# A change to a kernel

A Trainium2 kernel in raw Bass. Each change is traced through the code before it is run; then its result is given, and at the end why.

## The inputs

From the reference program:

~~~python
kernel_name = 'mk_dlrm_tower_d1_rec_r8_7b6139'
~~~

The reference program's inputs, by name, type and shape:

~~~text
dense_ctx: float32 [512, 16]
ids: int32 [512, 39]
tbl_0: float32 [12500, 16]
tbl_1: float32 [1250, 16]
tbl_2: float32 [1250, 16]
tbl_3: float32 [1250, 16]
tbl_4: float32 [1250, 16]
tbl_5: float32 [1250, 16]
tbl_6: float32 [125000, 16]
tbl_7: float32 [1000, 16]
tbl_8: float32 [1250, 16]
tbl_9: float32 [12500, 16]
tbl_10: float32 [1250, 16]
tbl_11: float32 [125000, 16]
tbl_12: float32 [1000, 16]
tbl_13: float32 [125000, 16]
tbl_14: float32 [1000, 16]
tbl_15: float32 [12500, 16]
tbl_16: float32 [12500, 16]
tbl_17: float32 [125000, 16]
tbl_18: float32 [1000, 16]
tbl_19: float32 [125000, 16]
tbl_20: float32 [1250, 16]
tbl_21: float32 [1250, 16]
tbl_22: float32 [1000, 16]
tbl_23: float32 [1000, 16]
tbl_24: float32 [125000, 16]
tbl_25: float32 [12500, 16]
tbl_26: float32 [125000, 16]
tbl_27: float32 [12500, 16]
tbl_28: float32 [1250, 16]
tbl_29: float32 [125000, 16]
tbl_30: float32 [1250, 16]
tbl_31: float32 [12500, 16]
tbl_32: float32 [125000, 16]
tbl_33: float32 [1250, 16]
tbl_34: float32 [125000, 16]
tbl_35: float32 [125000, 16]
tbl_36: float32 [1250, 16]
tbl_37: float32 [1000, 16]
tbl_38: float32 [125000, 16]
W_top1: float32 [400, 512]
b_top1: float32 [512]
W_top2: float32 [512, 256]
b_top2: float32 [256]
W_top3: float32 [256, 1]
L0_rec_W0: float32 [128, 1521]
L0_rec_b0: float32 [128]
L0_rec_W1: float32 [128, 4992]
L0_rec_b1: float32 [128]
L0_rec_W2: float32 [128, 4992]
L0_rec_b2: float32 [128]
~~~

## The kernel

This version passes the check below. Parts that the changes do not touch are left out, as marked.

~~~python
from contextlib import ExitStack
import concourse.bass as bass
from concourse import mybir
F32 = mybir.dt.float32
F32R = mybir.dt.float32r
I32 = mybir.dt.int32
U32 = mybir.dt.uint32
ALU = mybir.AluOpType
ACT = mybir.ActivationFunctionType
AX = mybir.AxisListType
P = 128
B, NF, D, H = 512, 39, 16, 128
CH = B // P
SPC = 4
STEPS = CH * SPC
N = B * D // STEPS
BS = N // D
JL, KL = 8, 16
NJ = 5
NK0 = 3
NK1 = H // KL
ROWS_X0 = NK0 * KL
JLAST = NF - (NJ - 1) * JL
GB = P // D
GRP = N // P
NG = NF + 1
L0_TILES = [(0, 0, 0), (1, 0, 0), (0, 1, 1), (1, 1, 1), (2, 1, 0), (3, 1, 0), (4, 0, 1), (4, 1, 1), (4, 2, 0)]
L0_UNITS = [(0, 2), (2, 2), (4, 2), (6, 2), (8, 1)]
SPLIT_J = (0, 2, 3)
L1_UNITS = [(J, K) for half in (0, 4) for K in (half, half + 2) for J in range(NJ)]
HALF = len(L1_UNITS) // 2
UNITS = ([("L1", u) for u in L1_UNITS[:HALF]] + [("L0", u) for u in L0_UNITS] +
         [("L1", u) for u in L1_UNITS[HALF:]])
NU = len(UNITS)
L0_AT = HALF
L0_END = HALF + len(L0_UNITS)
def is_split(i):
    kind, u = UNITS[i]
    return kind == "L1" and u[0] in SPLIT_J
SPLIT_PER_STEP = sum(is_split(i) for i in range(NU))
WHOLE_PER_STEP = NU - SPLIT_PER_STEP
RING_W = 4
RING_S = 3
assert SPC * SPLIT_PER_STEP % RING_S == 0 and SPC * WHOLE_PER_STEP % RING_W == 0
class Step:
    def __init__(self, c, q, has_next=True):
        self.c, self.q, self.has_next = c, q, has_next
        self.static = isinstance(c, int)
    def count(self, per_step, const):
        return self.c * (SPC * per_step) + (per_step * self.q + const)
    def units(self):
        if self.q == -1 and self.static and self.c == 0:
            return list(range(L0_AT, L0_END))
        if not self.has_next:
            return list(range(L0_AT)) + list(range(L0_END, NU))
        return list(range(NU))
    def place(self, i, split):
        before = sum(is_split(u) == split for u in self.units() if u < i)
        if self.q == -1:
            return before, before
        per = SPLIT_PER_STEP if split else WHOLE_PER_STEP
        const = before + sum(is_split(u) == split for u in range(L0_AT, L0_END))
        return self.count(per, const), per * self.q + const
    def done(self, i, split):
        per = SPLIT_PER_STEP if split else WHOLE_PER_STEP
        first = sum(is_split(u) == split for u in range(L0_AT, L0_END))
        upto = sum(is_split(u) == split for u in self.units() if u <= i)
        if self.q == -1:
            return upto
        return self.count(per, first + upto)
def wait(eng, sem, value):
    if isinstance(value, int) and value <= 0:
        return
    eng.wait_ge(sem, value)
def build(nc, dense_ctx, ids, tables, w_top1, b_top1, w_top2, b_top2, w_top3, w0, b0, w1, b1, w2, b2,
          ident_in, mask_in, out):
    ctx = ExitStack()
    with ctx:
        def sb(name, shape, dt=F32):
            return ctx.enter_context(nc.sbuf_tensor(name, shape, dt))
        def ps(name):
            return ctx.enter_context(nc.psum_tensor(name, [P, 512], F32))
        def sem(name):
            return ctx.enter_context(nc.semaphore(name))
        x0_dram = nc.dram_tensor("x0_scratch", [ROWS_X0, B * D], F32).ap()
        x1_dram = nc.dram_tensor("x1_scratch", [STEPS, H, N], F32).ap()
        l1_tiles = [(J, K + m) for (J, K) in L1_UNITS for m in range(2)]
        l1_split = [t for t in l1_tiles if t[0] in SPLIT_J]
        l1_whole = [t for t in l1_tiles if t[0] not in SPLIT_J]
        w1_head = sb("w1_head", [P, len(l1_split), H], F32R)
        w1_tail = sb("w1_tail", [P, len(l1_split), H], F32R)
        w1_whole = sb("w1_whole", [P, len(l1_whole), H])
        w0_tiles = sb("w0_tiles", [P, len(L0_TILES), H])
        w2_tiles = sb("w2_tiles", [P, NF, H])
        ident = sb("ident", [P, P])
        mask = sb("mask", [P, GB])
        bias = sb("bias", [P, 3])
        bias16 = sb("bias16", [P, 1])
        bias_top = sb("bias_top", [P, 6])
        wt3 = sb("wt3", [P, 2])
        dense = sb("dense", [P, CH, 16])
        dense_t = sb("dense_t", [16, B])
        g_sum = sb("g_sum", [P, NG, P])
        raw = g_sum[:, 0:NF, :].rearrange("p a b -> p (a b)")
        rep_j = sb("rep_j", [P, 2, NJ, N])
# ... lines 106 to 123 left out
        z0 = sb("z0", [P, B])
        z1 = sb("z1", [P, B])
        z2 = sb("z2", [P, B])
        wt1 = rep_j[:, 0, 0:4, :]
        wt2 = rep_k[:].rearrange("p a n -> p (a n)")[:, 0:4 * 256].rearrange("p (t m) -> p t m", t=4)
        h1 = rep_x1[:, 0:4, :]
        h2 = rep_x1[:, 4:6, :]
        y_sb = sb("y_sb", [1, B])
        acc1 = [ps("acc1_even"), ps("acc1_odd")]
        acc0 = ps("acc0")
        turn_x2_ps = ps("turn_x2")
        turn_x0 = ps("turn_x0")
        g_ps = [ps("g_even"), ps("g_odd")]
        z2_ps = ps("z2_ps")
        ld_const, ld_w0, ld_w1, ld_w2, ld_top = sem("ld_const"), sem("ld_w0"), sem("ld_w1"), sem("ld_w2"), sem("ld_top")
        ld_dense = sem("ld_dense")
        ld_idx, gathered = sem("ld_idx"), sem("gathered")
        x0_stored, x1_stored = sem("x0_stored"), sem("x1_stored")
        ld_rep_j, ld_rep_k, ld_x1_a, ld_x1_b = sem("ld_rep_j"), sem("ld_rep_k"), sem("ld_x1_a"), sem("ld_x1_b")
        out_stored = sem("out_stored")
        sp_passed, pe_passed, pool_passed = sem("sp_passed"), sem("pe_passed"), sem("pool_passed")
        w0_staged, w0_zeroed, w_turned, w_copied, w_tailed = (sem("w0_staged"), sem("w0_zeroed"), sem("w_turned"),
# ... lines 146 to 148 left out
        full_ready, head_ready, tail_ready, split_used = (sem("full_ready"), sem("head_ready"), sem("tail_ready"),
                                                          sem("split_used"))
        x1_made, x2_made, z0_made = sem("x1_made"), sem("x2_made"), sem("z0_made")
# ... lines 152 to 154 left out
        g_summed, g_made, z1_made, z2_summed, z2_made = (sem("g_summed"), sem("g_made"), sem("z1_made"),
                                                         sem("z2_summed"), sem("z2_made"))
        dense_turned, dense_made = sem("dense_turned"), sem("dense_made")
        h1_summed, h1_made, h2_summed, h2_made, y_summed, y_made = (
            sem("h1_summed"), sem("h1_made"), sem("h2_summed"), sem("h2_made"), sem("y_summed"), sem("y_made"))
        w1_view = raw.rearrange("h (j k) -> h j k", j=NF).rearrange("h j (l g) -> h j l g", g=NK1)
        turns = []
        def w1_source(J, K):
            return w1_view[:, J * JL:min(J * JL + JL, NF), :, K]
# ... lines 164 to 166 left out
        for kind, tiles in (("split", l1_split), ("whole", l1_whole)):
# ... lines 168 to 175 left out
        last_w1_turn = len(turns)
# ... lines 177 to 180 left out
        splits_upto = [sum(t[2] == "split" for t in turns[:g + 1]) for g in range(len(turns))]
        def turn_dst(kind, rows, a, n):
            dst = {"w0": w0_tiles, "split": w1_head, "whole": w1_whole, "w2": w2_tiles}[kind]
            return dst[0:rows, a:a + n, :]
        PE_TURN_X2, PE_G = 5, (9, 16)
        PE_EMB = (3, 8, 13, 18)
        PE_X0P = (9, 13, 17, 21)
        PE_Z2 = 21
        DVE_SUM_X1 = 21
        LAG = 2
        def used(eng, st, i):
            wait(eng, split_used if is_split(i) else whole_used, st.done(i, is_split(i)))
        def k_rows(J):
            return JLAST * KL if J == NJ - 1 else P
        block = ctx.enter_context(nc.Block())
        @block.sync
        def _(sp):
            def settle():
                sp.sem_inc(sp_passed, 1)
            sp.dma_start(ident[:], ident_in).then_inc(ld_const, 16)
            sp.dma_start(mask[:], mask_in).then_inc(ld_const, 16)
            for i, b_ in enumerate((b0, b1, b2)):
                sp.dma_start(bias[:, i:i + 1], b_.rearrange("(p o) -> p o", o=1)).then_inc(ld_const, 16)
            sp.dma_start(w0_raw, w0).then_inc(ld_w0, 16)
            sp.dma_start(raw, w1).then_inc(ld_w1, 16)
            def store_x0(c):
                sp.wait_ge(x0_made, c * 4 + 4)
                settle()
                sp.dma_start(x0_dram[:, bass.ds(c * (P * D), P * D)], x0_sb[0:ROWS_X0, :]).then_inc(x0_stored, 16)
            def load_rep(st, q):
                settle()
                cols = bass.ds(st.count(N, 0), N)
                for J in range(NJ):
                    src = x0_dram[J * JL:(J + 1) * JL, cols].unsqueeze(1).to_broadcast([JL, KL, N])
                    sp.dma_start(rep_j[:, q % 2, J], src).then_inc(ld_rep_j, 16)
                for K in range(NK0):
                    src = x0_dram[K * KL:(K + 1) * KL, cols].unsqueeze(0).to_broadcast([JL, KL, N])
                    sp.dma_start(rep_k[:, K], src).then_inc(ld_rep_k, 16)
            def mults_done(st, i):
                settle()
                wait(sp, whole_ready, st.done(i, False))
                settle()
                if SPLIT_PER_STEP:
                    wait(sp, full_ready, st.done(i, True))
                    settle()
            def load_x1(st, half, semaphore):
                settle()
                src = x1_dram[bass.ds(st.count(1, 0), 1)].rearrange("s (l g) n -> (s l) g n", g=NK1)
                src = src[:, half * 4:half * 4 + 4, :].rearrange("l g n -> l (g n)").unsqueeze(0).to_broadcast([JL, KL, 4 * N])
                sp.dma_start(rep_x1[:, half * 4:half * 4 + 4, :], src).then_inc(semaphore, 16)
            def store_x1(st):
                wait(sp, x1_made, st.count(1, 1))
                settle()
                dst = x1_dram[bass.ds(st.count(1, 0), 1)].rearrange("s k n -> (s k) n")
                sp.dma_start(dst, x1_sb[:]).then_inc(x1_stored, 16)
                wait(sp, x1_stored, st.count(16, 16))
                settle()
            for t in range(2):
                sp.dma_start(wt3[:, t:t + 1], w_top3[t * P:(t + 1) * P]).then_inc(ld_dense, 16)
            for t in range(6):
                b_ = b_top1[t * P:(t + 1) * P] if t < 4 else b_top2[(t - 4) * P:(t - 3) * P]
                sp.dma_start(bias_top[:, t:t + 1], b_.rearrange("(p o) -> p o", o=1)).then_inc(ld_dense, 16)
            sp.dma_start(dense[:], dense_ctx.rearrange("(c p) f -> p c f", p=P)).then_inc(ld_dense, 16)
            sp.wait_ge(w_turned, last_w1_turn)
            sp.dma_start(raw, w2).then_inc(ld_w2, 16)
            store_x0(0)
            sp.wait_ge(x0_stored, 16)
            load_rep(Step(0, 0), 0)
            store_x1(Step(0, 0))
            load_x1(Step(0, 0), 0, ld_x1_a)
            def step(c, q, has_next=True, chunk_after=False):
                st, prev, nxt = Step(c, q, has_next), Step(c, q - 1), Step(c, q + 1)
                mults_done(prev, NU - 1)
                load_x1(st, 1, ld_x1_b)
                if not has_next:
                    sp.dma_start(wt1[:, 0:3, :], w_top1[0:3 * P].rearrange("(t p) m -> p t m", p=P)).then_inc(ld_top, 16)
                    sp.dma_start(wt1[0:16, 3, :], w_top1[3 * P:3 * P + 16]).then_inc(ld_top, 16)
                    sp.dma_start(wt2, w_top2.rearrange("(t p) m -> p t m", p=P)).then_inc(ld_top, 16)
                    return
                if q == 3 and chunk_after:
                    wait(sp, x0_stored, c * 16 + 32)
                load_rep(nxt, q + 1)
                store_x1(nxt)
                mults_done(st, L0_AT - 1)
                load_x1(nxt, 0, ld_x1_a)
                if q == 2 and chunk_after:
                    store_x0(c + 1)
            step(0, 0)
            step(0, 1)
            with sp.Fori(0, CH - 1) as c:
                for q in range(2, 6):
                    step(c, q, chunk_after=True)
            for q in range(2, 4):
                step(CH - 1, q, has_next=q < 3)
            sp.wait_ge(y_made, 1)
            sp.dma_start(out.rearrange("b o -> o b"), y_sb[:]).then_inc(out_stored, 16)
            sp.wait_ge(out_stored, 16)
        @block.gpsimd
        def _(pool):
            nc.gpsimd.memset(x0_sb[:], 0.0).then_inc(x0_zeroed, 1)
            def gather(c):
                if not (isinstance(c, int) and c == 0):
                    pool.wait_ge(gathered, c * (16 * NF))
                pool.dma_start(idx[:], ids[bass.ds(c * P, P), :]).then_inc(ld_idx, 16)
                pool.wait_ge(ld_idx, c * 16 + 16)
                if not (isinstance(c, int) and c == 0):
                    pool.wait_ge(emb_turned, c * 4)
                pool.sem_inc(pool_passed, 1)
                for f in range(NF):
                    pool.indirect_dma_start(
                        out=emb[:, f, :], out_offset=None, in_=tables[f],
                        in_offset=bass.IndirectOffsetOnAxis(ap=idx[:, f:f + 1].bitcast(U32), axis=0)
                    ).then_inc(gathered, 16)
            gather(0)
            with pool.Fori(1, CH) as c:
                gather(c)
        @block.tensor
        def _(pe):
            turned = [0]
            def turn_weights(g):
                srcs, rows, kind, _ = turns[g]
                if g >= len(turn_bank):
                    old = g - len(turn_bank)
                    pe.wait_ge(w_copied, old + 1)
                    wait(pe, w_tailed, splits_upto[old])
                for m, src in enumerate(srcs):
                    mm = pe.transpose(turn_bank[g % len(turn_bank)][0:rows, m * P:(m + 1) * P], src, ident[:])
                mm.then_inc(w_turned, 1)
            def turn_emb(c, part):
                if part == 0:
                    pe.wait_ge(gathered, c * (16 * NF) + 16 * NF)
                    wait(pe, x0p_made, c * 4)
                wait(pe, x0_made, c * 4 + part)
                pe.sem_inc(pe_passed, 1)
                for m in range(4):
                    mm = pe.transpose(turn_x0[0:NF, m * P:(m + 1) * P], emb[:, :, 4 * part + m], ident[:])
                mm.then_inc(emb_turned, 1)
            def turn_x0p(c, part):
                if part == 0:
                    pe.wait_ge(x0_made, c * 4 + 4)
                wait(pe, x0p_made, c * 4 + part)
                for m in range(GRP):
                    g = part * GRP + m
                    mm = pe.transpose(turn_x0[:, m * P:(m + 1) * P], x0_sb[:, g * P:(g + 1) * P], ident[:])
                mm.then_inc(x0_turned, 1)
            def unit(st, i):
                kind, u = UNITS[i]
                split = is_split(i)
                count, at = st.place(i, split)
                slot = at % (RING_S if split else RING_W)
                wait(pe, tail_ready if split else whole_ready, count + 1)
                if kind == "L0":
                    tiles = [(w0_tiles[:, t], P, t == 0, t == len(L0_TILES) - 1) for t in range(u[0], u[0] + u[1])]
                    acc = acc0
                    if i == L0_AT:
                        wait(pe, x1_made, st.count(1, 1))
                else:
                    J, K = u
                    tiles = []
                    for m in range(2):
                        r, first = k_rows(J), i == 0 and m == 0
                        last = i == NU - 1 and m == 1
                        if split:
                            n = l1_split.index((J, K + m))
                            tiles.append(((w1_head[0:r, n], w1_tail[0:r, n]), r, first, last))
                        else:
                            tiles.append((w1_whole[0:r, l1_whole.index((J, K + m))], r, first, last))
                    acc = acc1[st.q % 2]
                    if i == 0:
                        wait(pe, x2_made, st.count(1, -1))
                for m, (w, r, first, last) in enumerate(tiles):
                    if split:
                        head, tail = z_head[0:r, slot, m], z_tail[0:r, slot, m]
                        pe.matmul(acc[:], w[0], head, start=first, stop=False)
                        pe.matmul(acc[:], w[0], tail, start=False, stop=False)
                        mm = pe.matmul(acc[:], w[1], head, start=False, stop=last)
                    else:
                        mm = pe.matmul(acc[:], w, z_whole[0:r, slot, m], start=first, stop=last)
                mm.then_inc(split_used if split else whole_used, 1)
            def turn_x2(st):
                wait(pe, x2_made, st.count(1, 1))
                wait(pe, x2p_made, st.count(1, 0))
                for g in range(GRP):
                    mm = pe.transpose(turn_x2_ps[:, g * P:(g + 1) * P], x2_sb[:, g * P:(g + 1) * P], ident[:])
                mm.then_inc(x2_turned, 1)
            def g_products(st, groups):
                if groups[0] == 0:
                    wait(pe, x2p_made, st.count(1, 1))
                    wait(pe, blk_made, st.count(1, 1))
                for g in groups:
                    if g >= 2:
                        pe.wait_ge(g_made, st.count(GRP, g - 1))
                    pe.matmul(g_ps[g % 2][:, 0:NG * GB], x2_p[:, g], x0_blk[:, g].rearrange("p j b -> p (j b)"),
                              start=True, stop=True).then_inc(g_summed, 1)
            def l2_product(c):
                wait(pe, g_made, c * (GRP * SPC) + GRP * SPC)
                for j in range(NF):
                    mm = pe.matmul(z2_ps[:, 0:P], w2_tiles[:, j], g_sum[:, j, :], start=j == 0, stop=j == NF - 1)
                mm.then_inc(z2_summed, 1)
            def step(c, q, has_next=True, chunk_next=None):
                st, prev = Step(c, q, has_next), Step(c, q - 1)
                for i in st.units():
                    if not (st.static and c * SPC + q == 0):
                        if i == PE_TURN_X2:
                            turn_x2(prev)
                        if i in PE_G:
                            g_products(prev, (0, 1) if i == PE_G[0] else (2, 3))
                    if q == 2 and chunk_next is not None and i in PE_EMB:
                        turn_emb(chunk_next, PE_EMB.index(i))
                    if q == 4 and i in PE_X0P:
                        turn_x0p(chunk_next, PE_X0P.index(i))
                    if q == 4 and i == PE_Z2:
                        l2_product(c)
                    unit(st, i)
            pe.wait_ge(ld_const, 16 * 5)
            pe.wait_ge(w0_staged, len(L0_TILES))
            for g in range(last_w1_turn):
                if turns[g][2] != "w0":
                    pe.wait_ge(ld_w1, 16)
                turn_weights(g)
            for part in range(4):
                turn_emb(0, part)
            for part in range(SPC):
                turn_x0p(0, part)
            pe.wait_ge(ld_dense, 16 * 9)
            for m in range(CH):
                mm = pe.transpose(acc0[0:16, m * P:(m + 1) * P], dense[:, m], ident[:])
            mm.then_inc(dense_turned, 1)
            pe.wait_ge(ld_w2, 16)
            for g in range(last_w1_turn, len(turns)):
                turn_weights(g)
            pe.wait_ge(dense_made, 1)
            pe.wait_ge(w_copied, len(turns))
            wait(pe, w_tailed, splits_upto[-1])
            first = Step(0, -1)
            for i in first.units():
                unit(first, i)
            step(0, 0)
            step(0, 1)
            with pe.Fori(0, CH - 1) as c:
                for q in range(2, 6):
                    step(c, q, chunk_next=c + 1)
            for q in range(2, 4):
                step(CH - 1, q, has_next=q < 3)
            last = Step(CH - 1, 3, False)
            turn_x2(last)
            g_products(last, (0, 1))
            g_products(last, (2, 3))
            l2_product(CH - 1)
            pe.wait_ge(ld_top, 16 * 3)
            pe.wait_ge(z1_made, CH)
            pe.wait_ge(z0_made, STEPS)
            banks = [acc1[0], acc1[1], acc0, turn_x2_ps]
            for m in range(4):
                cols = slice(m * P, (m + 1) * P)
                pe.matmul(banks[m][:], wt1[0:16, 3, cols], dense_t[:], start=True, stop=False)
                pe.matmul(banks[m][:], wt1[:, 0, cols], z0[:], start=False, stop=False)
                pe.matmul(banks[m][:], wt1[:, 1, cols], z1[:], start=False, stop=False)
            pe.wait_ge(z2_made, CH)
            for m in range(4):
                cols = slice(m * P, (m + 1) * P)
                pe.matmul(banks[m][:], wt1[:, 2, cols], z2[:], start=False, stop=True).then_inc(h1_summed, 1)
            for t in range(4):
                pe.wait_ge(h1_made, t + 1)
                for m in range(2):
                    mm = pe.matmul(g_ps[m][:], wt2[:, t, m * P:(m + 1) * P], h1[:, t], start=t == 0, stop=t == 3)
                    if t == 3:
                        mm.then_inc(h2_summed, 1)
            for t in range(2):
                pe.wait_ge(h2_made, t + 1)
                mm = pe.matmul(turn_x0[0:1, :], wt3[:, t:t + 1], h2[:, t], start=t == 0, stop=t == 1)
            mm.then_inc(y_summed, 1)
        @block.vector
        def _(dve):
            nc.vector.memset(w0_sym, 0.0).then_inc(w0_zeroed, 1)
            dve.wait_ge(w0_zeroed, 1)
            dve.wait_ge(ld_w0, 16)
            w0_jk = w0_raw.rearrange("h (j k) -> h j k", j=NF)
            for t, (J, K, both) in enumerate(L0_TILES):
# ... lines 460 to 480 left out
            def operands(st, i):
                kind, u = UNITS[i]
                if kind == "L0":
                    slot = (st.q + 1) % 2
                    tiles = L0_TILES[u[0]:u[0] + u[1]]
                    J, K = tiles[0][0], tiles[0][1]
                    if len(tiles) == 1:
                        return rep_j[:, slot, J:J + 1], rep_k[:, K:K + 1]
                    if tiles[1][0] > J:
                        return rep_j[:, slot, J:J + 2], rep_k[:, K:K + 1].to_broadcast([P, 2, N])
                    return rep_j[:, slot, J:J + 1].to_broadcast([P, 2, N]), rep_k[:, K:K + 2]
                J, K = u
                return rep_j[:, st.q % 2, J:J + 1].to_broadcast([P, 2, N]), rep_x1[:, K:K + 2]
            def tail(st, i):
                count, at = st.place(i, True)
                slot = at % RING_S
                dve.wait_ge(head_ready, count + 1)
                wait(dve, split_used, count + (1 - RING_S))
                nc.vector.tensor_tensor(z_tail[:, slot], z_full[:, slot],
                                        z_head[:, slot].bitcast(F32), ALU.subtract).then_inc(tail_ready, 1)
            def product(st, i):
                split = is_split(i)
                count, at = st.place(i, split)
                slot = at % (RING_S if split else RING_W)
                if i == L0_AT:
                    dve.wait_ge(ld_rep_j, st.count(16 * NJ, 32 * NJ))
                    dve.wait_ge(ld_rep_k, st.count(16 * NK0, 32 * NK0))
                if i == 0:
                    dve.wait_ge(ld_x1_a, st.count(16, 16))
                if i == L0_END:
                    dve.wait_ge(ld_x1_b, st.count(16, 16))
                in0, in1 = operands(st, i)
                tiles = in0.shape[1]
                if split:
                    wait(dve, tail_ready, count + (1 - RING_S))
                    nc.vector.tensor_tensor(z_full[:, slot], in0, in1, ALU.mult).then_inc(full_ready, 1)
                else:
                    wait(dve, whole_used, count + (1 - RING_W))
                    nc.vector.tensor_tensor(z_whole[:, slot, 0:tiles], in0, in1, ALU.mult).then_inc(whole_ready, 1)
            def sum_x1(st):
                dve.wait_ge(x1_made, st.count(1, 1))
                nc.vector.tensor_reduce(z0[:, bass.ds(st.count(BS, 0), BS)], x1_sb[:].rearrange("p (b d) -> p b d", d=D),
                                        AX.X, ALU.add).then_inc(z0_made, 1)
            def step(c, q, has_next=True):
                st = Step(c, q, has_next)
                late = None
                for i in st.units():
                    product(st, i)
                    if late is not None:
                        tail(st, late)
                    late = i if is_split(i) else None
                    if i == DVE_SUM_X1 and has_next and q >= 0:
                        sum_x1(Step(c, q + 1))
            dve.wait_ge(w_turned, sum(t[2] == "w0" for t in turns))
            step(0, -1)
            sum_x1(Step(0, 0))
            step(0, 0)
            step(0, 1)
            with dve.Fori(0, CH - 1) as c:
# ... lines 540 to 544 left out
        def _(act):
            act.wait_ge(ld_const, 16 * 5)
            def copy_turned(g):
                srcs, rows, kind, a = turns[g]
                act.wait_ge(w_turned, g + 1)
                m = len(srcs)
                nc.scalar.activation(turn_dst(kind, rows, a, m),
                                     turn_bank[g % len(turn_bank)][0:rows, 0:m * P].rearrange("p (t h) -> p t h", t=m),
                                     ACT.Copy).then_inc(w_copied, 1)
            def copy_emb(c, part):
                if part == 0:
                    wait(act, x0_stored, c * 16)
                    wait(act, x0_turned, c * SPC)
                act.wait_ge(emb_turned, c * 4 + (part + 1))
                dst = x0_sb[0:NF, :].rearrange("j (b d) -> j b d", d=D)[:, :, 4 * part:4 * part + 4]
                nc.scalar.activation(dst.rearrange("j b m -> j m b"),
                                     turn_x0[0:NF, :].rearrange("j (m b) -> j m b", m=4), ACT.Copy).then_inc(x0_made, 1)
            def copy_x0p(c, part):
                act.wait_ge(x0_turned, c * SPC + (part + 1))
                nc.scalar.activation(x0_p[:, part * GRP:(part + 1) * GRP, :],
                                     turn_x0[:].rearrange("p (g j) -> p g j", g=GRP)[:, :, 0:NF],
                                     ACT.Copy).then_inc(x0p_made, 1)
            def make_x1(st):
                used(act, Step(st.c, st.q - 1), L0_END - 1)
                wait(act, x1_stored, st.count(16, 0))
                wait(act, z0_made, st.count(1, 0))
                nc.scalar.activation(x1_sb[:], acc0[:], ACT.Identity, bias=bias[:, 0:1]).then_inc(x1_made, 1)
            def make_x2(st):
                used(act, st, NU - 1)
                wait(act, x2_turned, st.count(1, 0))
                nc.scalar.activation(x2_sb[:], acc1[st.q % 2][:], ACT.Identity, bias=bias[:, 1:2]).then_inc(x2_made, 1)
            def make_blk(st):
                wait(act, g_summed, st.count(GRP, 0))
                part = st.q % SPC
                act.wait_ge(x0p_made, st.count(1, SPC - part))
                for b_ in range(GB):
                    ins = nc.scalar.activation(x0_blk[:, :, 0:NF, b_], x0_p[:, part * GRP:(part + 1) * GRP, :], ACT.Copy,
                                               scale=mask[:, b_:b_ + 1])
                ins.then_inc(blk_made, 1)
            def make_x2p(st):
                act.wait_ge(x2_turned, st.count(1, 1))
                wait(act, g_summed, st.count(GRP, 0))
                nc.scalar.activation(x2_p[:], turn_x2_ps[:].rearrange("p (g h) -> p g h", g=GRP),
                                     ACT.Copy).then_inc(x2p_made, 1)
            def copy_g(st, groups):
                if st.q % SPC == 0 and groups[0] == 0:
                    wait(act, z2_summed, st.c + st.q // SPC)
                for g in groups:
                    act.wait_ge(g_summed, st.count(GRP, g + 1))
                    b_ = (st.q % SPC) * BS + g * GB
                    nc.scalar.activation(g_sum[:, :, b_:b_ + GB],
                                         g_ps[g % 2][:, 0:NG * GB].rearrange("p (j b) -> p j b", b=GB),
                                         ACT.Copy).then_inc(g_made, 1)
            def make_z1(c):
                act.wait_ge(g_made, c * (SPC * GRP) + SPC * GRP)
                nc.scalar.activation(z1[:, bass.ds(c * P, P)], g_sum[:, NF, :], ACT.Copy).then_inc(z1_made, 1)
            def make_z2(c):
                act.wait_ge(z2_summed, c + 1)
                nc.scalar.activation(z2[:, bass.ds(c * P, P)], z2_ps[:, 0:P], ACT.Identity,
                                     bias=bias16[:]).then_inc(z2_made, 1)
            def head(st, i):
                count, at = st.place(i, True)
                slot = at % RING_S
                act.wait_ge(full_ready, count + 1)
                wait(act, split_used, count + (1 - RING_S))
                nc.scalar.activation(z_head[:, slot], z_full[:, slot], ACT.Copy).then_inc(head_ready, 1)
            def step(c, q, has_next=True, chunk_next=None):
                st, prev = Step(c, q, has_next), Step(c, q - 1)
                first = st.static and c * SPC + q == 0
                for i in st.units():
                    if is_split(i):
                        head(st, i)
                    if not first:
                        if i == 2:
                            make_x2(prev)
                        if i == 3:
                            make_blk(prev)
                        if i == PE_TURN_X2 + LAG:
                            make_x2p(prev)
                        if i == PE_G[0] + LAG or (not has_next and i == L0_END):
                            copy_g(prev, (0, 1))
                        if i == PE_G[1] + LAG:
                            copy_g(prev, (2, 3))
                    if q == 2 and chunk_next is not None and i - LAG in PE_EMB:
                        copy_emb(chunk_next, PE_EMB.index(i - LAG))
                    if q == 4 and i - LAG in PE_X0P:
                        copy_x0p(chunk_next, PE_X0P.index(i - LAG))
                    if i == L0_END + LAG and has_next:
                        make_x1(Step(c, q + 1))
                    if q == 4 and i == PE_G[1] + LAG + 1:
                        make_z1(c)
                    if q == 4 and i == PE_Z2 + LAG:
                        make_z2(c)
            for g in range(last_w1_turn):
                copy_turned(g)
            act.wait_ge(x0_zeroed, 1)
            for part in range(4):
                copy_emb(0, part)
            for part in range(SPC):
                copy_x0p(0, part)
            act.wait_ge(dense_turned, 1)
            nc.scalar.activation(dense_t[:], acc0[0:16, :], ACT.Copy).then_inc(dense_made, 1)
            for g in range(last_w1_turn, len(turns)):
                copy_turned(g)
            make_x1(Step(0, 0))
            act.wait_ge(blk_ones, GRP)
            act.wait_ge(b2_scaled, 1)
            step(0, 0)
            step(0, 1)
# ... lines 654 to 663 left out
            copy_g(last, (2, 3))
            make_z1(CH - 1)
            make_z2(CH - 1)
            banks = [acc1[0], acc1[1], acc0, turn_x2_ps]
            for t in range(4):
                act.wait_ge(h1_summed, t + 1)
                nc.scalar.activation(h1[:, t], banks[t][:], ACT.Relu, bias=bias_top[:, t:t + 1]).then_inc(h1_made, 1)
            for t in range(2):
                act.wait_ge(h2_summed, t + 1)
                nc.scalar.activation(h2[:, t], g_ps[t][:], ACT.Relu, bias=bias_top[:, 4 + t:5 + t]).then_inc(h2_made, 1)
            act.wait_ge(y_summed, 1)
            nc.scalar.activation(y_sb[:], turn_x0[0:1, :], ACT.Copy).then_inc(y_made, 1)
def kernel(**inputs):
    import numpy as _np
    import concourse.bacc as _bacc
# ... lines 679 to 682 left out
    def take(name, a):
        a = _np.ascontiguousarray(a)
        arrays[f"in_{name}"] = a
        return nc.dram_tensor(f"in_{name}", a.shape, _mybir.dt.from_np(a.dtype), kind="ExternalInput").ap()
    ap = {name: take(name, a) for name, a in inputs.items()}
    ident = take("ident", _np.eye(128, dtype=_np.float32))
    mask = take("mask", _np.repeat(_np.eye(8, dtype=_np.float32), 16, axis=0))
    out = nc.dram_tensor("out", (512, 1), _mybir.dt.float32, kind="ExternalOutput").ap()
# ... lines 691 to 696 left out
~~~

## The check

Each version is built for the chip and then run in the instruction-level simulator with its race detector on. The run must end, and the outputs must be finite and agree with the reference within bounds. A version can fail by a data race, a semaphore race, a deadlock, NaN or inf, wrong values, a read of memory that it has not written, or a refusal by the build. The simulator fills memory that was never written with NaN and refuses most reads of bytes that still belong to an earlier tile.

## Change 1, to the kernel above

~~~diff
--- before.py
+++ after.py
@@ -26,18 +26,21 @@
 NG = NF + 1
 L0_TILES = [(0, 0, 0), (1, 0, 0), (0, 1, 1), (1, 1, 1), (2, 1, 0), (3, 1, 0), (4, 0, 1), (4, 1, 1), (4, 2, 0)]
 L0_UNITS = [(0, 2), (2, 2), (4, 2), (6, 2), (8, 1)]
-SPLIT_J = (0, 2, 3)
-L1_UNITS = [(J, K) for half in (0, 4) for K in (half, half + 2) for J in range(NJ)]
-HALF = len(L1_UNITS) // 2
-UNITS = ([("L1", u) for u in L1_UNITS[:HALF]] + [("L0", u) for u in L0_UNITS] +
-         [("L1", u) for u in L1_UNITS[HALF:]])
+A_UNITS = [(J, K) for K in (0, 2) for J in range(NJ)]
+B_UNITS = [(J, K) for K in (4, 6) for J in range(NJ)]
+UNITS = ([("A", u) for u in A_UNITS] + [("B", u) for u in B_UNITS])
+L0_FIRST = 7
+for n_, u_ in enumerate(L0_UNITS):
+    UNITS.insert(L0_FIRST + 2 * n_, ("L0", u_))
 NU = len(UNITS)
-L0_AT = HALF
-L0_END = HALF + len(L0_UNITS)
+L0_ALL = [i for i, (kind, _) in enumerate(UNITS) if kind == "L0"]
+L0_LAST = L0_ALL[-1]
+A_LAST = max(i for i, (kind, _) in enumerate(UNITS) if kind == "A")
+B_FIRST = min(i for i, (kind, _) in enumerate(UNITS) if kind == "B")
+SPLIT = [i for i in range(0, NU - 1, 2) if i not in L0_ALL]
 def is_split(i):
-    kind, u = UNITS[i]
-    return kind == "L1" and u[0] in SPLIT_J
-SPLIT_PER_STEP = sum(is_split(i) for i in range(NU))
+    return i in SPLIT
+SPLIT_PER_STEP = len(SPLIT)
 WHOLE_PER_STEP = NU - SPLIT_PER_STEP
 RING_W = 4
 RING_S = 3
@@ -49,25 +52,25 @@
     def count(self, per_step, const):
         return self.c * (SPC * per_step) + (per_step * self.q + const)
     def units(self):
-        if self.q == -1 and self.static and self.c == 0:
-            return list(range(L0_AT, L0_END))
+        if self.q == -1:
+            return L0_ALL
+        rest = [i for i in range(NU) if i not in L0_ALL]
         if not self.has_next:
-            return list(range(L0_AT)) + list(range(L0_END, NU))
+            return rest
+        if self.static and self.c * SPC + self.q == 0:
+            return L0_ALL + rest
         return list(range(NU))
-    def place(self, i, split):
-        before = sum(is_split(u) == split for u in self.units() if u < i)
+    def place(self, i, split, through=0):
+        order = self.units()
+        upto = order if i is None else order[:order.index(i) + through]
+        before = sum(is_split(u) == split for u in upto)
         if self.q == -1:
             return before, before
         per = SPLIT_PER_STEP if split else WHOLE_PER_STEP
-        const = before + sum(is_split(u) == split for u in range(L0_AT, L0_END))
+        const = before + sum(is_split(u) == split for u in L0_ALL)
         return self.count(per, const), per * self.q + const
     def done(self, i, split):
-        per = SPLIT_PER_STEP if split else WHOLE_PER_STEP
-        first = sum(is_split(u) == split for u in range(L0_AT, L0_END))
-        upto = sum(is_split(u) == split for u in self.units() if u <= i)
-        if self.q == -1:
-            return upto
-        return self.count(per, first + upto)
+        return self.place(i, split, 1)[0]
 def wait(eng, sem, value):
     if isinstance(value, int) and value <= 0:
         return
@@ -84,9 +87,10 @@
             return ctx.enter_context(nc.semaphore(name))
         x0_dram = nc.dram_tensor("x0_scratch", [ROWS_X0, B * D], F32).ap()
         x1_dram = nc.dram_tensor("x1_scratch", [STEPS, H, N], F32).ap()
-        l1_tiles = [(J, K + m) for (J, K) in L1_UNITS for m in range(2)]
-        l1_split = [t for t in l1_tiles if t[0] in SPLIT_J]
-        l1_whole = [t for t in l1_tiles if t[0] not in SPLIT_J]
+        l1_split, l1_whole = ([(u[0], u[1] + m) for i, (kind, u) in enumerate(UNITS) if kind != "L0"
+                               and is_split(i) == split for m in range(2)] for split in (True, False))
+        l1_split.sort(key=lambda t: t[0] == NJ - 1)
+        l1_whole.sort(key=lambda t: t[0] == NJ - 1)
         w1_head = sb("w1_head", [P, len(l1_split), H], F32R)
         w1_tail = sb("w1_tail", [P, len(l1_split), H], F32R)
         w1_whole = sb("w1_whole", [P, len(l1_whole), H])
@@ -135,6 +139,7 @@
         turn_x0 = ps("turn_x0")
         g_ps = [ps("g_even"), ps("g_odd")]
         z2_ps = ps("z2_ps")
+        h1_ps = [acc1[0], acc0, turn_x0, acc1[1]]
         ld_const, ld_w0, ld_w1, ld_w2, ld_top = sem("ld_const"), sem("ld_w0"), sem("ld_w1"), sem("ld_w2"), sem("ld_top")
         ld_dense = sem("ld_dense")
         ld_idx, gathered = sem("ld_idx"), sem("gathered")
@@ -186,7 +191,7 @@
         PE_EMB = (3, 8, 13, 18)
         PE_X0P = (9, 13, 17, 21)
         PE_Z2 = 21
-        DVE_SUM_X1 = 21
+        DVE_LAG = 5
         LAG = 2
         def used(eng, st, i):
             wait(eng, split_used if is_split(i) else whole_used, st.done(i, is_split(i)))
@@ -207,12 +212,15 @@
                 sp.wait_ge(x0_made, c * 4 + 4)
                 settle()
                 sp.dma_start(x0_dram[:, bass.ds(c * (P * D), P * D)], x0_sb[0:ROWS_X0, :]).then_inc(x0_stored, 16)
-            def load_rep(st, q):
+            def load_rep_j(st):
                 settle()
                 cols = bass.ds(st.count(N, 0), N)
                 for J in range(NJ):
                     src = x0_dram[J * JL:(J + 1) * JL, cols].unsqueeze(1).to_broadcast([JL, KL, N])
-                    sp.dma_start(rep_j[:, q % 2, J], src).then_inc(ld_rep_j, 16)
+                    sp.dma_start(rep_j[:, st.q % 2, J], src).then_inc(ld_rep_j, 16)
+            def load_rep_k(st):
+                settle()
+                cols = bass.ds(st.count(N, 0), N)
                 for K in range(NK0):
                     src = x0_dram[K * KL:(K + 1) * KL, cols].unsqueeze(0).to_broadcast([JL, KL, N])
                     sp.dma_start(rep_k[:, K], src).then_inc(ld_rep_k, 16)
@@ -220,9 +228,8 @@
                 settle()
                 wait(sp, whole_ready, st.done(i, False))
                 settle()
-                if SPLIT_PER_STEP:
-                    wait(sp, full_ready, st.done(i, True))
-                    settle()
+                wait(sp, full_ready, st.done(i, True))
+                settle()
             def load_x1(st, half, semaphore):
                 settle()
                 src = x1_dram[bass.ds(st.count(1, 0), 1)].rearrange("s (l g) n -> (s l) g n", g=NK1)
@@ -245,12 +252,20 @@
             sp.dma_start(raw, w2).then_inc(ld_w2, 16)
             store_x0(0)
             sp.wait_ge(x0_stored, 16)
-            load_rep(Step(0, 0), 0)
+            load_rep_j(Step(0, 0))
+            load_rep_k(Step(0, 0))
+            load_rep_j(Step(0, 1))
+            mults_done(Step(0, -1), None)
+            load_rep_k(Step(0, 1))
             store_x1(Step(0, 0))
             load_x1(Step(0, 0), 0, ld_x1_a)
+            load_x1(Step(0, 0), 1, ld_x1_b)
+            store_x1(Step(0, 1))
+            mults_done(Step(0, 0), A_LAST)
+            load_x1(Step(0, 1), 0, ld_x1_a)
             def step(c, q, has_next=True, chunk_after=False):
                 st, prev, nxt = Step(c, q, has_next), Step(c, q - 1), Step(c, q + 1)
-                mults_done(prev, NU - 1)
+                mults_done(prev, None)
                 load_x1(st, 1, ld_x1_b)
                 if not has_next:
                     sp.dma_start(wt1[:, 0:3, :], w_top1[0:3 * P].rearrange("(t p) m -> p t m", p=P)).then_inc(ld_top, 16)
@@ -259,13 +274,13 @@
                     return
                 if q == 3 and chunk_after:
                     wait(sp, x0_stored, c * 16 + 32)
-                load_rep(nxt, q + 1)
+                load_rep_j(nxt)
+                load_rep_k(nxt)
                 store_x1(nxt)
-                mults_done(st, L0_AT - 1)
+                mults_done(st, A_LAST)
                 load_x1(nxt, 0, ld_x1_a)
                 if q == 2 and chunk_after:
                     store_x0(c + 1)
-            step(0, 0)
             step(0, 1)
             with sp.Fori(0, CH - 1) as c:
                 for q in range(2, 6):
@@ -332,7 +347,7 @@
                 if kind == "L0":
                     tiles = [(w0_tiles[:, t], P, t == 0, t == len(L0_TILES) - 1) for t in range(u[0], u[0] + u[1])]
                     acc = acc0
-                    if i == L0_AT:
+                    if i == L0_FIRST:
                         wait(pe, x1_made, st.count(1, 1))
                 else:
                     J, K = u
@@ -379,17 +394,17 @@
                 mm.then_inc(z2_summed, 1)
             def step(c, q, has_next=True, chunk_next=None):
                 st, prev = Step(c, q, has_next), Step(c, q - 1)
-                for i in st.units():
+                for n, i in enumerate(st.units()):
                     if not (st.static and c * SPC + q == 0):
-                        if i == PE_TURN_X2:
+                        if n == PE_TURN_X2:
                             turn_x2(prev)
-                        if i in PE_G:
-                            g_products(prev, (0, 1) if i == PE_G[0] else (2, 3))
-                    if q == 2 and chunk_next is not None and i in PE_EMB:
-                        turn_emb(chunk_next, PE_EMB.index(i))
-                    if q == 4 and i in PE_X0P:
-                        turn_x0p(chunk_next, PE_X0P.index(i))
-                    if q == 4 and i == PE_Z2:
+                        if n in PE_G:
+                            g_products(prev, (0, 1) if n == PE_G[0] else (2, 3))
+                    if q == 2 and chunk_next is not None and n in PE_EMB:
+                        turn_emb(chunk_next, PE_EMB.index(n))
+                    if q == 4 and n in PE_X0P:
+                        turn_x0p(chunk_next, PE_X0P.index(n))
+                    if q == 4 and n == PE_Z2:
                         l2_product(c)
                     unit(st, i)
             pe.wait_ge(ld_const, 16 * 5)
@@ -398,23 +413,22 @@
                 if turns[g][2] != "w0":
                     pe.wait_ge(ld_w1, 16)
                 turn_weights(g)
-            for part in range(4):
-                turn_emb(0, part)
-            for part in range(SPC):
-                turn_x0p(0, part)
-            pe.wait_ge(ld_dense, 16 * 9)
-            for m in range(CH):
-                mm = pe.transpose(acc0[0:16, m * P:(m + 1) * P], dense[:, m], ident[:])
-            mm.then_inc(dense_turned, 1)
             pe.wait_ge(ld_w2, 16)
             for g in range(last_w1_turn, len(turns)):
                 turn_weights(g)
-            pe.wait_ge(dense_made, 1)
+            pe.wait_ge(ld_dense, 16 * 9)
             pe.wait_ge(w_copied, len(turns))
             wait(pe, w_tailed, splits_upto[-1])
+            for m in range(CH):
+                mm = pe.transpose(z2_ps[0:16, m * P:(m + 1) * P], dense[:, m], ident[:])
+            mm.then_inc(dense_turned, 1)
+            for part in range(4):
+                turn_emb(0, part)
             first = Step(0, -1)
             for i in first.units():
                 unit(first, i)
+            for part in range(SPC):
+                turn_x0p(0, part)
             step(0, 0)
             step(0, 1)
             with pe.Fori(0, CH - 1) as c:
@@ -423,23 +437,31 @@
             for q in range(2, 4):
                 step(CH - 1, q, has_next=q < 3)
             last = Step(CH - 1, 3, False)
+            def top1(m, t, **flags):
+                rhs = (z0[:], z1[:], z2[:], dense_t[:])[t]
+                w = wt1[0:16, 3, m * P:(m + 1) * P] if t == 3 else wt1[:, t, m * P:(m + 1) * P]
+                return pe.matmul(h1_ps[m][:], w, rhs, **{"start": False, "stop": False, **flags})
+            pe.wait_ge(ld_top, 16 * 3)
+            pe.wait_ge(z0_made, STEPS)
+            pe.wait_ge(dense_made, 1)
+            top1(0, 3, start=True)
+            top1(0, 0)
             turn_x2(last)
+            top1(1, 3, start=True)
+            top1(1, 0)
             g_products(last, (0, 1))
+            top1(2, 3, start=True)
+            top1(2, 0)
             g_products(last, (2, 3))
+            top1(3, 3, start=True)
+            top1(3, 0)
+            pe.wait_ge(z1_made, CH)
+            for m in range(4):
+                top1(m, 1)
             l2_product(CH - 1)
-            pe.wait_ge(ld_top, 16 * 3)
-            pe.wait_ge(z1_made, CH)
-            pe.wait_ge(z0_made, STEPS)
-            banks = [acc1[0], acc1[1], acc0, turn_x2_ps]
-            for m in range(4):
-                cols = slice(m * P, (m + 1) * P)
-                pe.matmul(banks[m][:], wt1[0:16, 3, cols], dense_t[:], start=True, stop=False)
-                pe.matmul(banks[m][:], wt1[:, 0, cols], z0[:], start=False, stop=False)
-                pe.matmul(banks[m][:], wt1[:, 1, cols], z1[:], start=False, stop=False)
             pe.wait_ge(z2_made, CH)
             for m in range(4):
-                cols = slice(m * P, (m + 1) * P)
-                pe.matmul(banks[m][:], wt1[:, 2, cols], z2[:], start=False, stop=True).then_inc(h1_summed, 1)
+                top1(m, 2, stop=True).then_inc(h1_summed, 1)
             for t in range(4):
                 pe.wait_ge(h1_made, t + 1)
                 for m in range(2):
@@ -448,7 +470,7 @@
                         mm.then_inc(h2_summed, 1)
             for t in range(2):
                 pe.wait_ge(h2_made, t + 1)
-                mm = pe.matmul(turn_x0[0:1, :], wt3[:, t:t + 1], h2[:, t], start=t == 0, stop=t == 1)
+                mm = pe.matmul(turn_x2_ps[0:1, :], wt3[:, t:t + 1], h2[:, t], start=t == 0, stop=t == 1)
             mm.then_inc(y_summed, 1)
         @block.vector
         def _(dve):
@@ -502,12 +524,12 @@
                 split = is_split(i)
                 count, at = st.place(i, split)
                 slot = at % (RING_S if split else RING_W)
-                if i == L0_AT:
+                if i == L0_FIRST:
                     dve.wait_ge(ld_rep_j, st.count(16 * NJ, 32 * NJ))
                     dve.wait_ge(ld_rep_k, st.count(16 * NK0, 32 * NK0))
                 if i == 0:
                     dve.wait_ge(ld_x1_a, st.count(16, 16))
-                if i == L0_END:
+                if i == B_FIRST:
                     dve.wait_ge(ld_x1_b, st.count(16, 16))
                 in0, in1 = operands(st, i)
                 tiles = in0.shape[1]
@@ -524,16 +546,18 @@
             def step(c, q, has_next=True):
                 st = Step(c, q, has_next)
                 late = None
-                for i in st.units():
+                order = st.units()
+                for n, i in enumerate(order):
                     product(st, i)
                     if late is not None:
                         tail(st, late)
                     late = i if is_split(i) else None
-                    if i == DVE_SUM_X1 and has_next and q >= 0:
+                    if has_next and q >= 0 and n == order.index(L0_LAST) + DVE_LAG:
+                        if st.static and c * SPC + q == 0:
+                            sum_x1(st)
                         sum_x1(Step(c, q + 1))
             dve.wait_ge(w_turned, sum(t[2] == "w0" for t in turns))
             step(0, -1)
-            sum_x1(Step(0, 0))
             step(0, 0)
             step(0, 1)
             with dve.Fori(0, CH - 1) as c:
@@ -565,7 +589,7 @@
                                      turn_x0[:].rearrange("p (g j) -> p g j", g=GRP)[:, :, 0:NF],
                                      ACT.Copy).then_inc(x0p_made, 1)
             def make_x1(st):
-                used(act, Step(st.c, st.q - 1), L0_END - 1)
+                used(act, Step(st.c, st.q - 1), L0_LAST)
                 wait(act, x1_stored, st.count(16, 0))
                 wait(act, z0_made, st.count(1, 0))
                 nc.scalar.activation(x1_sb[:], acc0[:], ACT.Identity, bias=bias[:, 0:1]).then_inc(x1_made, 1)
@@ -611,42 +635,41 @@
             def step(c, q, has_next=True, chunk_next=None):
                 st, prev = Step(c, q, has_next), Step(c, q - 1)
                 first = st.static and c * SPC + q == 0
-                for i in st.units():
+                order = st.units()
+                for n, i in enumerate(order):
                     if is_split(i):
                         head(st, i)
                     if not first:
-                        if i == 2:
+                        if n == 2:
                             make_x2(prev)
-                        if i == 3:
+                        if n == 3:
                             make_blk(prev)
-                        if i == PE_TURN_X2 + LAG:
+                        if n == PE_TURN_X2 + LAG:
                             make_x2p(prev)
-                        if i == PE_G[0] + LAG or (not has_next and i == L0_END):
+                        if n == PE_G[0] + LAG:
                             copy_g(prev, (0, 1))
-                        if i == PE_G[1] + LAG:
+                        if n == PE_G[1] + LAG:
                             copy_g(prev, (2, 3))
-                    if q == 2 and chunk_next is not None and i - LAG in PE_EMB:
-                        copy_emb(chunk_next, PE_EMB.index(i - LAG))
-                    if q == 4 and i - LAG in PE_X0P:
-                        copy_x0p(chunk_next, PE_X0P.index(i - LAG))
-                    if i == L0_END + LAG and has_next:
+                    if q == 2 and chunk_next is not None and n - LAG in PE_EMB:
+                        copy_emb(chunk_next, PE_EMB.index(n - LAG))
+                    if q == 4 and n - LAG in PE_X0P:
+                        copy_x0p(chunk_next, PE_X0P.index(n - LAG))
+                    if has_next and n == order.index(L0_LAST) + LAG:
                         make_x1(Step(c, q + 1))
-                    if q == 4 and i == PE_G[1] + LAG + 1:
+                    if q == 4 and n == PE_G[1] + LAG + 1:
                         make_z1(c)
-                    if q == 4 and i == PE_Z2 + LAG:
+                    if q == 4 and n == PE_Z2 + LAG:
                         make_z2(c)
-            for g in range(last_w1_turn):
+            for g in range(len(turns)):
                 copy_turned(g)
+            act.wait_ge(dense_turned, 1)
+            nc.scalar.activation(dense_t[:], z2_ps[0:16, :], ACT.Copy).then_inc(dense_made, 1)
             act.wait_ge(x0_zeroed, 1)
             for part in range(4):
                 copy_emb(0, part)
+            make_x1(Step(0, 0))
             for part in range(SPC):
                 copy_x0p(0, part)
-            act.wait_ge(dense_turned, 1)
-            nc.scalar.activation(dense_t[:], acc0[0:16, :], ACT.Copy).then_inc(dense_made, 1)
-            for g in range(last_w1_turn, len(turns)):
-                copy_turned(g)
-            make_x1(Step(0, 0))
             act.wait_ge(blk_ones, GRP)
             act.wait_ge(b2_scaled, 1)
             step(0, 0)
@@ -664,15 +687,14 @@
             copy_g(last, (2, 3))
             make_z1(CH - 1)
             make_z2(CH - 1)
-            banks = [acc1[0], acc1[1], acc0, turn_x2_ps]
             for t in range(4):
                 act.wait_ge(h1_summed, t + 1)
-                nc.scalar.activation(h1[:, t], banks[t][:], ACT.Relu, bias=bias_top[:, t:t + 1]).then_inc(h1_made, 1)
+                nc.scalar.activation(h1[:, t], h1_ps[t][:], ACT.Relu, bias=bias_top[:, t:t + 1]).then_inc(h1_made, 1)
             for t in range(2):
                 act.wait_ge(h2_summed, t + 1)
                 nc.scalar.activation(h2[:, t], g_ps[t][:], ACT.Relu, bias=bias_top[:, 4 + t:5 + t]).then_inc(h2_made, 1)
             act.wait_ge(y_summed, 1)
-            nc.scalar.activation(y_sb[:], turn_x0[0:1, :], ACT.Copy).then_inc(y_made, 1)
+            nc.scalar.activation(y_sb[:], turn_x2_ps[0:1, :], ACT.Copy).then_inc(y_made, 1)
 def kernel(**inputs):
     import numpy as _np
     import concourse.bacc as _bacc
~~~

### Trace

1. The hunks in order:
- Unit table: `UNITS` becomes an A/B list with L0 units inserted at 7, 9, 11, 13, 15. `SPLIT` becomes even indices. `L0_LAST`, `A_LAST`, `B_FIRST` appear.
- `Step.units`, `place`, `done`: order lists. Step (0,0) runs `L0_ALL + rest`.
- `l1_split`, `l1_whole`: rebuilt and sorted, J=4 last.
- `h1_ps`: new bank list. `DVE_SUM_X1 = 21` becomes `DVE_LAG = 5`.
- SP: `load_rep` splits in two, the prologue is extended, `step(0, 0)` goes.
- PE: hooks by position `n`; dense transposes move to `z2_ps`; embeddings follow the weights; the tail is interleaved through `top1`; the final row goes to `turn_x2_ps`.
- DVE: new waits by unit, `sum_x1(Step(0, 0))` moves from after `step(0, -1)` into `step(0, 0)`.
- ACT: hooks by position; the prologue is reordered, with `make_x1(Step(0, 0))` before `copy_x0p`; `h1_ps` is read.

2. Table. After insertion: A at 0-6, 8, 10, 12; L0 at 7, 9, 11, 13, 15; B at 14 and 16-24. So `NU` = 25, `A_LAST` = 12, `B_FIRST` = 14, `L0_LAST` = 15. `SPLIT` holds the evens 0 to 22, none of them L0, which gives 12; whole is 13. 4·12 % 3 = 0 and 4·13 % 4 = 0, so the asserts hold. Tile totals are 24 and 16, as before (three of five J split before), so the weight buffers keep their sizes. The grouping of weights into turns is left out.

3. Does counting survive the new orders? Step (0,-1) makes 5 whole units, counts 0-4. Step (0,0) has L0 first: const = before + 5, so counts 5-9, then whole units 1, 3, 5 and so on. For unit 24, `done` is the last whole of every order, so `make_x2` waits for the final acc1 product. Unit 0 still starts acc1 and unit 24 stops it. Counts agree.

4. SP prologue. `load_rep_j(Step(0, 0))`, `load_rep_k(Step(0, 0))`, `load_rep_j(Step(0, 1))` are issued with only `settle()` between. DVE's first L0 waits `ld_rep_j` at 80·(-1)+160 = 80. Ten DMAs of 16 can be in flight on that one semaphore. The Trainium skill's page on DMA says two in-flight DMAs sharing a semaphore can let a later one fill the earlier one's count, and that completion is not FIFO per issuing engine. The old code had `store_x1(Step(0, 0))`, which waits `x1_made`, between the two loads. So 80 can be met by the slot-1 loads before all slot-0 loads have landed. This is a possible fault, dependent on completion timing and on how the detector models one queue.

5. `ld_rep_k` for step 1 follows `mults_done(Step(0, -1), None)`, whose 5 whole products come after DVE passed 48. That one is ordered. The reload of `ld_x1_a` for step 1 follows `mults_done(Step(0, 0), A_LAST)`, also ordered.

6. PE and ACT prologue. PE waits `w_copied` and `w_tailed` for all turns, then transposes dense into `z2_ps`, then the embeddings. ACT runs all `copy_turned`, dense, `copy_emb`, then `make_x1(Step(0, 0))`, waiting `whole_used` at 5. DVE's L0 products need x0 stored, which needs `copy_emb`, already past. PE runs `first.units()` before `turn_x0p`, matching ACT's order. `z0_made` at count 0 is skipped. `x1_made` becomes 1, and this part proceeds.

7. Now the moved `sum_x1`. Who needs `z0_made`? `make_x1(st)` has `wait(act, z0_made, st.count(1, 0))`; for Step (0,1) that is 1. The only increment is in `sum_x1`, and the first call is now inside DVE `step(0, 0)` under `n == order.index(L0_LAST) + DVE_LAG`. With order = [7, 9, 11, 13, 15, 0, 1, 2, 3, 4, ...], index of 15 is 4, so DVE reaches it at n = 9, after `product` there.

8. ACT in `step(0, 0)`: `n == order.index(L0_LAST) + LAG` is n = 6 (unit 1). Before it, n = 5 runs `head(st, 0)`, giving `head_ready` = 1. At n = 6 ACT enters `make_x1(Step(0, 1))`: `x1_stored` 16 arrives from SP's `store_x1(Step(0, 0))`, and then it waits for `z0_made` ≥ 1. `head(st, 2)` comes only at n = 7, behind that wait on the same instruction stream.

9. Can DVE reach n = 9 with only one head made?
- n = 5: `product` of unit 0; late = 0.
- n = 6: `product` of unit 1, `tail` of 0 waits `head_ready` ≥ 1, met; late = None.
- n = 7: `product` of unit 2 (split count 1, slot 1; `wait(dve, tail_ready, 1 - 2)` is skipped); late = 2.
- n = 8: `product` of unit 3, then `tail(st, 2)`: place gives count 1, so `dve.wait_ge(head_ready, 2)`.

The second `head_ready` increment is `head(st, 2)`, which ACT has not issued. DVE stops at n = 8 and never issues `sum_x1(st)` at n = 9.

10. Does another path feed either semaphore? `head_ready` is incremented only in `head`; `z0_made` only in `sum_x1`. The DVE prologue prints `step(0, -1)` then `step(0, 0)` with no `sum_x1` between, and `step(0, -1)` fails its `q >= 0` test. So ACT waits on DVE and DVE on ACT. The removed line had supplied `z0_made` = 1 before any L1 product. SP then also stays in `store_x1(Step(0, 1))` on `x1_made` ≥ 2. The cycle does not depend on timing.

11. Would middle steps have it? For q = 2, `make_x1(Step(c, 3))` needs sums through step 2, made during step 1. Only the first step closes the loop on itself.

12. Tail, briefly: `h1_ps` uses acc1[0], acc0, turn_x0, acc1[1]. The last step is q = 3, so acc1[1] is its bank; `top1(3, ...)` comes after `turn_x2(last)`, which waits for `x2_made`. ACT has read that bank by then. `turn_x2_ps` gets the final row after `h2_made`, long after `make_x2p`. Nothing found there.

13. Weighing: the shared `ld_rep_j` count of step 4 is earlier in program order, but it depends on how DMA completions interleave. The ACT/DVE cycle of steps 8-9 is met on every schedule, in the first full step. The forecast is a hang, with a semaphore race as the main alternative.

Verdict before the run: it deadlocks (chance of passing: 3 in 100).

### Result

The version failed with a semaphore race.

~~~text
SemaphoreRace: DVE (I-2521) waits for semaphore $110 ld_rep_j >= 80, which can be met by SP (I-75) (incremented it to 16), SP (I-76) (incremented it to 32), SP (I-77) (incremented it to 48), SP (I-78) (incremented it to 64), SP (I-79) (incremented it to 80) and also by SP (I-78) (incremented it to 64), SP (I-79) (incremented it to 80), SP (I-85) (incremented it to 96), SP (I-86) (incremented it to 112), SP (I-87) (incremented it to 128): on hardware the wait may pass after either.
~~~

## Trying a fix

Step 4 holds: I-75 to I-79 are the slot-0 `ld_rep_j` loads; likely I-85 to I-87 are slot-1 ones. They must follow DVE's wait, as `mults_done(Step(0, -1), None)` provides. Steps 7 to 9 also hold, so `sum_x1(Step(0, 0))` is again put before `step(0, 0)`, ahead of `tail(st, 2)` where DVE stops.

~~~diff
--- before.py
+++ after.py
@@ -255,6 +255,6 @@
             load_rep_j(Step(0, 0))
             load_rep_k(Step(0, 0))
+            mults_done(Step(0, -1), None)
             load_rep_j(Step(0, 1))
-            mults_done(Step(0, -1), None)
             load_rep_k(Step(0, 1))
             store_x1(Step(0, 0))
@@ -554,9 +554,8 @@
                     late = i if is_split(i) else None
                     if has_next and q >= 0 and n == order.index(L0_LAST) + DVE_LAG:
-                        if st.static and c * SPC + q == 0:
-                            sum_x1(st)
                         sum_x1(Step(c, q + 1))
             dve.wait_ge(w_turned, sum(t[2] == "w0" for t in turns))
             step(0, -1)
+            sum_x1(Step(0, 0))
             step(0, 0)
             step(0, 1)
~~~

The slot-1 loads now follow `whole_ready` at 5, which DVE reaches only after its wait for 80. The restored sum gives `z0_made` 1 before any L1 product, so ACT passes `make_x1(Step(0, 1))` and issues `head(st, 2)`. The total of sums stays at `STEPS`, and every other count is unchanged. The remaining risk is a hidden fault in the reordered prologue, in the tail or in buffers declared on left-out lines. A pass is expected. Chance of passing: 82 in 100.

The patched version passed the check.

The run confirms that the two edits together remove the reported race and that the version ends with right values; it was not run on a chip. Neither edit was tested alone, so the need for the restored `sum_x1(Step(0, 0))` rests on the count of steps 7 to 9. The patch cures the race. It gives up the early slot-1 load, which could overlap the first L0 products. The try says that the slot-1 loads "must follow DVE's wait"; that is stricter than the rule, since it is enough that they follow the five slot-0 increments. A `sp.wait_ge(ld_rep_j, 16 * NJ)` before that load would give this order and let the load start before the L0 products are done; that form was not run.

## Why change 1 failed

A wait for a count is sound when each increment that it does not count is ordered after the wait, or after the increments that it does count. That follows from how such waits are judged, and the slot-1 loads had neither order. `settle()` only increments `sp_passed`. Before the change, `store_x1(Step(0, 0))` stood between the two loads; it waits `x1_made`, which follows the L0 products and so DVE's own wait.

The Trainium skill's DMA page says that completion is not FIFO per issuing engine and that two in-flight DMAs sharing a semaphore can pass the wait early, as observed on trn2. So a chip could read stale `rep_j`.

The trace in hindsight. Step 13 went wrong. Step 4 had the cause and the right numbers, yet step 13 put it second because "it depends on how DMA completions interleave". That assumed the detector needs an unlucky schedule; the message says "can be met by", so it judges the possible increments, not the observed one. The wait is in DVE's `step(0, -1)`, before the stop at n = 8 in `step(0, 0)`, so it is met first anyway. The printed prologue order showed that.

The cycle of steps 7 to 10 recounts correctly, but no run shows it by itself. The patched version does not have it, since its first sum comes before `step(0, 0)`.

To carry over. When a change issues a second group of DMAs on one semaphore before the first group's wait has passed, check whether the later increments can fill the earlier count. They cannot if the second group is issued only after the first group's full count has arrived. Rank that by where the wait stands in program order, even if a certain deadlock follows.
